# A change to a kernel

A Trainium2 kernel in raw Bass. Each change is traced through the code before it is run; then its result is given, and at the end why.

## The inputs

From the reference program:

~~~python
kernel_name = 'mk_conv_seq_d2_conv_nchw512_0d2925'
_drawn_inputs = setup_inputs
def setup_inputs(seed: int = 0):
    np.random.seed(seed)
    _w = jnp.asarray
    def _rec_inputs():
        import jax
        import jax.numpy as jnp
        _gk = jax.random.key(seed)
        x = 7.22e-05 + 1 * jax.random.normal(jax.random.fold_in(_gk, 1), (4, 512, 64, 64), jnp.float32)
        return x
    x = _rec_inputs()
    def _L0_conv_setup():
        import jax, jax.numpy as jnp
        import numpy as np
        B, C, H, W = (4, 512, 64, 64)
        CI = C // 4
        key = jax.random.key(seed)
        ks = jax.random.split(key, 9)
        s = 1.0 / np.sqrt(C)
        si = 1.0 / np.sqrt(CI)
        return {'x': jax.random.normal(ks[0], (B, C, H, W), dtype=jnp.float32), 'wq': jax.random.uniform(ks[1], (CI, C), jnp.float32, -s, s), 'bq': jax.random.uniform(ks[2], (CI,), jnp.float32, -s, s), 'wk': jax.random.uniform(ks[3], (CI, C), jnp.float32, -s, s), 'bk': jax.random.uniform(ks[4], (CI,), jnp.float32, -s, s), 'wv': jax.random.uniform(ks[5], (CI, C), jnp.float32, -s, s), 'bv': jax.random.uniform(ks[6], (CI,), jnp.float32, -s, s), 'wo': jax.random.uniform(ks[7], (C, CI), jnp.float32, -si, si), 'bo': jax.random.uniform(ks[8], (C,), jnp.float32, -si, si)}
    _L0_conv_all = _L0_conv_setup()
    _L0_conv_in = {k: v for k, v in _L0_conv_all.items() if k in ('wq', 'bq', 'wk', 'bk', 'wv', 'bv', 'wo', 'bo', )}
    del _L0_conv_all
    def _L1_conv_setup():
        import jax, jax.numpy as jnp
        import numpy as np
        CB = 4
        CD = 128
        key = jax.random.key(seed)
        kx, kw = jax.random.split(key)
        x = jax.random.normal(kx, (8, 512, 128, 128), dtype=jnp.float32)
        wc = jax.random.normal(kw, (CB, CD, CD), dtype=jnp.float32) * 0.02
        return {'x': x, 'wc': wc}
    _L1_conv_all = _L1_conv_setup()
    _L1_conv_in = {k: v for k, v in _L1_conv_all.items() if k in ('wc', )}
    del _L1_conv_all
    return {
        "x": x,
        "L0_conv_wq": _L0_conv_in["wq"],
        "L0_conv_bq": _L0_conv_in["bq"],
        "L0_conv_wk": _L0_conv_in["wk"],
        "L0_conv_bk": _L0_conv_in["bk"],
        "L0_conv_wv": _L0_conv_in["wv"],
        "L0_conv_bv": _L0_conv_in["bv"],
        "L0_conv_wo": _L0_conv_in["wo"],
        "L0_conv_bo": _L0_conv_in["bo"],
        "L1_conv_wc": _L1_conv_in["wc"],
    }
def setup_inputs(seed=0):
    import zlib
    import numpy as np
    out = dict(_drawn_inputs(seed))
    spreads = {}
    factors = {'L0_conv_bq': 4.046, 'L0_conv_bk': 8.0, 'L0_conv_bv': 3.607}
    for name, (base, spread) in spreads.items():
        noise = np.random.default_rng([zlib.crc32(name.encode()), seed]).standard_normal(out[name].shape)
        drawn = base * np.exp(spread * noise) if base else spread * noise
        out[name] = jnp.asarray(drawn.astype(out[name].dtype))
    for name, factor in factors.items():
        out[name] = (out[name] * factor).astype(out[name].dtype)
    return out
~~~

## The kernel

This version passes the check below. Parts that the changes do not touch are left out, as marked.

~~~python
import concourse.bass as bass
from concourse import mybir
from contextlib import ExitStack
def attention_conv_kernel(nc: bass.Bass, x: bass.AP, wq: bass.AP, bq: bass.AP, wk: bass.AP,
                          bk: bass.AP, wv: bass.AP, bv: bass.AP, wo: bass.AP, bo: bass.AP,
                          wc: bass.AP, out: bass.AP):
    fp32 = mybir.dt.float32
    fp32r = mybir.dt.float32r
    ALU = mybir.AluOpType
    ACT = mybir.ActivationFunctionType
    AX = mybir.AxisListType
    B, C, H, W = x.shape
    N = H * W
    P = 128
    CT = C // P
    QC = 512
    CHUNKS = N // QC
    PAIRS = N // P // 2
    PT = QC // P
    G = B * CHUNKS
    LAST = PAIRS - 1
    SPLIT = 3
    TILES = SPLIT * CHUNKS
    START = CT
    assert wq.shape[0] == P and wc.shape[1] == P and PAIRS == 2 * CHUNKS and B >= 3 and CT == PT == 4
    x_v = x.rearrange("b (c p) h w -> p b c (h w)", p=P)
    out_v = out.rearrange("b (c p) h w -> p b c (h w)", p=P)
    q_dram = [nc.dram_tensor(f"q_{part}_scratch", [G, P, QC], fp32, kind="Internal").ap()
              for part in ("hi", "lo")]
    k_dram = [nc.dram_tensor(f"k_{part}_scratch", [G, P, QC], fp32, kind="Internal").ap()
              for part in ("hi", "lo")]
    v_dram = [nc.dram_tensor(f"v_{part}_scratch", [G, P, SPLIT * P], fp32, kind="Internal").ap()
              for part in ("hi", "lo")]
    vn_dram = nc.dram_tensor("v_nat_scratch", [G, P, P], fp32, kind="Internal").ap()
    ctx = ExitStack()
    with ctx:
        def sb(name, shape, dt=fp32):
            return ctx.enter_context(nc.sbuf_tensor(name, shape, dt))
        def sem(name):
            return ctx.enter_context(nc.semaphore(name))
        wT_hi = sb("wT_hi", [P, 2, CT, P], fp32r)
        wT_lo = sb("wT_lo", [P, 2, CT, P], fp32r)
        wvT = sb("wvT", [P, CT, P])
        M_sb = sb("M_sb", [P, CT, P])
        woM_hi = sb("woM_hi", [P, CT, P], fp32r)
        woM_lo = sb("woM_lo", [P, CT, P], fp32r)
        bq_c = sb("bq_c", [P, 1])
        bk_c = sb("bk_c", [P, 1])
        bv_c = sb("bv_c", [P, 1])
        bo_c = sb("bo_c", [P, CT])
        y_bias = sb("y_bias", [P, CT])
        ident = sb("ident", [P, P])
        ones = sb("ones", [P, P])
        s_sb = sb("s_sb", [P, PAIRS, 2, QC])
        w_nat = s_sb[:, PAIRS - 2:PAIRS, :, :].rearrange("p a b n -> p (a b) n")
        wo_nat = w_nat[:, 3, :].rearrange("p (g c) -> p g c", g=CT)
        x_last = s_sb[:, 0:2, :, :].rearrange("p a b n -> p (a b) n")
        x_raw = sb("x_raw", [P, CT, QC])
        xs_hi = sb("xs_hi", [P, CT, QC], fp32r)
        xs_lo = sb("xs_lo", [P, CT, QC], fp32r)
# ... lines 61 to 69 left out
        stage_nat = sb("stage_nat", [P, P])
        even_hi = sb("even_hi", [P, 2, QC], fp32r)
        even_lo = sb("even_lo", [P, 2, QC], fp32r)
        odd_hi = sb("odd_hi", [P, QC], fp32r)
        odd_lo = sb("odd_lo", [P, QC], fp32r)
        odd_nat = sb("odd_nat", [P, 2, QC])
        max_sb = sb("max_sb", [P, 2, QC])
        max_col = sb("max_col", [P, PT])
        max_all = sb("max_all", [P, QC])
        sum_sb = sb("sum_sb", [P, QC])
        nat_sum = sb("nat_sum", [P, QC])
        warm = sb("warm", [P, 1])
# ... lines 82 to 84 left out
        def bank(name, shape):
            return ctx.enter_context(nc.psum_tensor(name, shape, fp32))
        s_ps = bank("s_ps", [P, 2, 2, QC])
        p_ps = bank("p_ps", [P, 2, QC])
        pv_ps = bank("pv_ps", [P, QC])
        w_ps = bank("w_ps", [P, QC])
# ... lines 91 to 95 left out
        maxt_ps = s_ps[:, 0, 1, :].rearrange("p (k j) -> p k j", k=PT)
        sumb_ps = s_ps[:, 1, 0, :]
        maxb_ps = s_ps[:, 1, 1, :]
        wqkv_loaded = sem("wqkv_loaded")
        b_loaded = sem("b_loaded")
        w2_loaded = sem("w2_loaded")
        consts_ready = sem("consts_ready")
        ident_zero = sem("ident_zero")
        m_ready = sem("m_ready")
        setup_ps = sem("setup_ps")
        setup_hi = sem("setup_hi")
        setup_saved = sem("setup_saved")
        x0_loaded = [sem(f"x0_loaded{n}") for n in range(CHUNKS)]
        xk_loaded = [sem(f"xk_loaded{c}") for c in range(CT)]
        xy_loaded = [sem(f"xy_loaded{c}") for c in range(CT)]
        x_last_loaded = sem("x_last_loaded")
# ... lines 112 to 118 left out
        xs_hi_done = sem("xs_hi_done")
        xs_lo_done = sem("xs_lo_done")
# ... lines 121 to 145 left out
        natsum_done = sem("natsum_done")
        pv_done = sem("pv_done")
        total_done = sem("total_done")
        sumb_ready = sem("sumb_ready")
        rsum_done = sem("rsum_done")
        a_done = sem("a_done")
        a_hi_done = sem("a_hi_done")
# ... lines 153 to 155 left out
        SETUP_STEPS = 3 + CT + 1
        LOADS2 = 2 + CT
        V_AT = 2
        V_OUT_AT = 5
        K_AT = {7: (0,), 8: (1, 2), 9: (3,)}
        K_OUT_AT = 9
        Q_AT = {11: (0,), 12: (1, 2), 13: (3,)}
        Q_OUT_AT = 13
        Y_LOAD_AT = 10
        A_AT = 3
        Y_LAST_AT = 8
        DVE_SUBS = (2, 4, 6, 10, 12, 14)
        POOL_SUBS = tuple(p for p in range(PAIRS) if p not in DVE_SUBS)
        XS_AT = 5
        NAT_LAG = 3
        def tiles(p):
            i = SPLIT * (p // 2)
            return [(i + 2, 0)] if p % 2 else [(i, 0), (i + 1, 1)]
        block = ctx.enter_context(nc.Block())
        @block.sync
        def _(sp):
            def x_part(n, c):
                return x_v[:, n // CHUNKS, c, (n % CHUNKS) * QC:(n % CHUNKS + 1) * QC]
            def load_first(n):
                sp.dma_start(s_sb[:, 2 * n:2 * n + 2, :, :].rearrange("p a b n -> p (a b) n"),
                             x_v[:, 0, :, n * QC:(n + 1) * QC]).then_inc(x0_loaded[n], 16)
            def spill_q(n):
                sp.wait_ge(q_lo_done, n + 1)
                sp.dma_start(q_dram[0][n], stage_hi[:, :].bitcast(fp32)).then_inc(q_spilled, 16)
                sp.dma_start(q_dram[1][n], stage_lo[:, :].bitcast(fp32)).then_inc(q_spilled, 16)
            def spill_k(n):
                sp.wait_ge(k_lo_done, n + 1)
                sp.dma_start(k_dram[0][n], stage_hi[:, :].bitcast(fp32)).then_inc(k_spilled, 16)
                sp.dma_start(k_dram[1][n], stage_lo[:, :].bitcast(fp32)).then_inc(k_spilled, 16)
            def spill_v(n):
                sp.wait_ge(v_lo_done, n + 1)
                sp.dma_start(v_dram[0][n], stage_hi[:, 0:SPLIT * P].bitcast(fp32)).then_inc(v_spilled, 16)
                sp.dma_start(v_dram[1][n], stage_lo[:, 0:SPLIT * P].bitcast(fp32)).then_inc(v_spilled, 16)
                sp.dma_start(vn_dram[n], stage_nat[:, :]).then_inc(v_spilled, 16)
            def load_q(m):
                sp.wait_ge(q_spilled, 32 * m)
                sp.wait_ge(s_ready, PAIRS * m)
                sp.dma_start(q_hi[:, :].bitcast(fp32), q_dram[0][m]).then_inc(q_loaded, 16)
                sp.dma_start(q_lo[:, :].bitcast(fp32), q_dram[1][m]).then_inc(q_loaded, 16)
            def reload_k(n):
                t = n % CHUNKS
                sp.wait_ge(s_ready, PAIRS * (n - t - 1) + 2 * t + 2)
                sp.wait_ge(k_spilled, 32 * (n - CHUNKS + 1))
                sp.dma_start(k_hi[:, t * QC:(t + 1) * QC].bitcast(fp32), k_dram[0][n]).then_inc(k_loaded[t], 16)
                sp.dma_start(k_lo[:, t * QC:(t + 1) * QC].bitcast(fp32), k_dram[1][n]).then_inc(k_loaded[t], 16)
            def reload_v(n):
                t = n % CHUNKS
                sp.wait_ge(pv_done, PAIRS * (n - t - 1) + 2 * t + 2)
                sp.wait_ge(v_spilled, 48 * (n - CHUNKS + 1))
                part = slice(SPLIT * t, SPLIT * (t + 1))
                sp.dma_start(v_hi[:, part, :].rearrange("p a c -> p (a c)").bitcast(fp32), v_dram[0][n])\
                  .then_inc(v_loaded[t], 16)
                sp.dma_start(v_lo[:, part, :].rearrange("p a c -> p (a c)").bitcast(fp32), v_dram[1][n])\
                  .then_inc(v_loaded[t], 16)
                sp.dma_start(v_nat[:, t, :], vn_dram[n]).then_inc(v_loaded[t], 16)
            def load_xk(g):
                n = g + CHUNKS
                for c in range(CT):
                    if g >= 2:
                        sp.wait_ge(y_stored[c], 16 * (g - 1))
                    elif g == 1:
                        sp.wait_ge(vx_ready, n)
                        sp.wait_ge(xs_lo_done, CT * (n - 1) + c + 1)
                    sp.dma_start(x_raw[:, c, :], x_part(n, c)).then_inc(xk_loaded[c], 16)
            def load_xy(m, project):
                for c in range(CT):
                    if project:
                        n = m + 1 + CHUNKS
                        sp.wait_ge(vx_ready, n + 1)
                        sp.wait_ge(xs_lo_done, CT * n + c + 1)
                    else:
                        sp.wait_ge(y_stored[c], 16 * m)
                    sp.dma_start(x_raw[:, c, :], x_part(m, c)).then_inc(xy_loaded[c], 16)
            def store(m, c, of):
                sp.wait_ge(y_saved, START + CT * m + c + 1)
                sp.dma_start(out_v[:, m // CHUNKS, c, (m % CHUNKS) * QC:(m % CHUNKS + 1) * QC],
                             of[:, c, :]).then_inc(y_stored[c], 16)
            def period(g):
                t = g % CHUNKS
                project = g < G - CHUNKS
                more = g < G - CHUNKS
                n = g + CHUNKS
                if project:
                    load_xk(g)
                for p in range(PAIRS):
                    if g and p == (Y_LOAD_AT if g < G - 1 else 0):
                        load_xy(g - 1, project)
                    if project and p == V_OUT_AT:
                        spill_v(n)
                    if project and p == K_OUT_AT:
                        spill_k(n)
                    if project and p == Q_OUT_AT:
                        spill_q(n)
                    if more and p % 2 and p < LAST and t == CHUNKS - 2:
                        reload_k(g + 2 + p // 2)
                    if more and p == K_OUT_AT and t == CHUNKS - 1:
                        reload_k(g + CHUNKS)
                    if more and p % 2 == 0 and p and t == CHUNKS - 1:
                        reload_v(g + p // 2)
                if g == G - 1:
                    sp.wait_ge(expn_done, CHUNKS * g + 1)
                    sp.dma_start(x_last, x_v[:, g // CHUNKS, :, t * QC:(t + 1) * QC])\
                      .then_inc(x_last_loaded, 16)
                if g:
                    store(g - 1, 0, x_raw)
                if g + 2 < G:
                    load_q(g + 2)
                if g:
                    for c in range(1, CT):
                        store(g - 1, c, x_raw)
                if more and t == CHUNKS - 1:
                    reload_v(g + CHUNKS)
            for i, w in enumerate((wq, wk, wv)):
                sp.dma_start(w_nat[:, i, :], w).then_inc(wqkv_loaded, 16)
            load_first(0)
            for column, bias in ((bq_c, bq), (bk_c, bk), (bv_c, bv)):
                sp.dma_start(column[:, :], bias.rearrange("(p a) -> p a", a=1)).then_inc(b_loaded, 16)
            load_first(1)
            sp.dma_start(wo_nat, wo.rearrange("(g p) c -> p g c", p=P)).then_inc(w2_loaded, 16)
            sp.dma_start(M_sb[:, :, :], wc.rearrange("g j k -> j g k")).then_inc(w2_loaded, 16)
            for i in range(CT):
                sp.dma_start(bo_c[:, i:i + 1], bo[i * P:(i + 1) * P].rearrange("(p a) -> p a", a=1))\
                  .then_inc(w2_loaded, 16)
            for n in range(2, CHUNKS - 1):
                load_first(n)
            for n in range(1, CHUNKS - 1):
                if n == CT + 1:
                    sp.wait_ge(setup_saved, SETUP_STEPS)
                    load_first(CHUNKS - 1)
                spill_q(n)
# ... lines 291 to 297 left out
                sp.wait_ge(y_stored[c], 16 * G)
        @block.tensor
        def _(pe):
            pe.wait_ge(wqkv_loaded, 16 * 3)
            pe.wait_ge(consts_ready, 2)
            for i in range(3):
                if i:
                    pe.wait_ge(setup_saved, i)
                for c in range(CT):
                    mm = pe.transpose(w_ps[:, c * P:(c + 1) * P], w_nat[:, i, c * P:(c + 1) * P],
                                      ident[:, :])
                mm.then_inc(setup_ps, 1)
            pe.wait_ge(setup_saved, 3)
            def second_weights(t):
                if t > CT:
                    return
                pe.wait_ge(m_ready, 1)
                pe.wait_ge(setup_saved, 3 + t)
                if t < CT:
                    pe.matmul(pv_ps[:, 0:P], wo_nat[:, t, :], M_sb[:, t, :], start=True, stop=True)\
                      .then_inc(setup_ps, 1)
                    return
                pe.wait_ge(b_loaded, 16 * 3)
                for i in range(CT):
                    pe.matmul(pv_ps[:, i:i + 1], woM_lo[:, i, :].bitcast(fp32), bv_c[:, :],
                              start=True, stop=False)
                    pe.matmul(pv_ps[:, i:i + 1], woM_hi[:, i, :].bitcast(fp32), bv_c[:, :],
                              start=False, stop=False)
                    mm = pe.matmul(pv_ps[:, i:i + 1], M_sb[:, i, :], bo_c[:, i:i + 1],
                                   start=False, stop=True)
                mm.then_inc(setup_ps, 1)
            def split_product(o, a_lo, a_hi, b_lo, b_hi, start, stop):
                pe.matmul(o, a_lo, b_hi, start=start, stop=False)
                pe.matmul(o, a_hi, b_lo, start=False, stop=False)
                return pe.matmul(o, a_hi, b_hi, start=False, stop=stop)
            def project_k(c, n):
                pe.wait_ge(xs_lo_done, CT * n + c + 1)
                mm = split_product(w_ps[:, :], wT_lo[:, 1, c, :], wT_hi[:, 1, c, :], xs_lo[:, c, :],
                                   xs_hi[:, c, :], start=(c == 0), stop=(c == CT - 1))
                if c == CT - 1:
                    mm.then_inc(kx_ready, 1)
            def project_q(c, n, to):
                pe.wait_ge(xs_lo_done, CT * n + c + 1)
                split_product(to, wT_lo[:, 0, c, :], wT_hi[:, 0, c, :], xs_lo[:, c, :], xs_hi[:, c, :],
                              start=(c == 0), stop=(c == CT - 1)).then_inc(xs_used, 1)
            def project_v(k, of, to):
                for c in range(CT):
                    mm = pe.matmul(to[:, k * P:(k + 1) * P], of[:, c, k * P:(k + 1) * P], wvT[:, c, :],
                                   start=(c == 0), stop=(c == CT - 1))
                if k == PT - 1:
                    mm.then_inc(vx_ready, 1)
            def scores(p, m):
                for h in range(2):
                    keys = slice((2 * p + h) * P, (2 * p + h + 1) * P)
                    mm = split_product(s_ps[:, p % 2, h, :], k_lo[:, keys], k_hi[:, keys],
                                       q_lo[:, :], q_hi[:, :], start=True, stop=True)
                mm.then_inc(s_ready, 1)
# ... lines 355 to 365 left out
            def layer2(c, m, of, to):
                pe.matmul(to, M_sb[:, c, :], of[:, c, :], start=True, stop=False)
                split_product(to, woM_lo[:, c, :], woM_hi[:, c, :], a_lo[:, :], a_hi[:, :],
                              start=False, stop=True).then_inc(y_ready, 1)
            def max_transpose(m):
                pe.wait_ge(max_folded, m + 1)
                for k in range(PT):
                    mm = pe.transpose(maxt_ps[:, k, :], max_sb[:, 0, k * P:(k + 1) * P], ident[:, :])
                mm.then_inc(maxt_ready, 1)
            def broadcast_column(to, column):
                for k in range(PT):
                    mm = pe.matmul(to[:, k * P:(k + 1) * P], column[:, k:k + 1].broadcast_to([P, P]),
                                   ident[:, :], start=True, stop=True)
                return mm
            def max_broadcast(m):
                pe.wait_ge(maxcol_done, m + 1)
                broadcast_column(maxb_ps, max_col).then_inc(maxb_ready, 1)
            def sum_broadcast(g, to=sumb_ps):
                pe.wait_ge(total_done, g + 1)
                pe.matmul(to, ones[:, :], sum_sb[:, :], start=True, stop=True).then_inc(sumb_ready, 1)
            def period(g, first=False, ahead=True, project=True, new_k=None, new_v=None):
                n = g + CHUNKS
                y = not first
# ... lines 389 to 451 left out
            def layer2_x(m, c):
                pe.matmul(y_last_ps[c], M_sb[:, c, :], x_last[:, c, :], start=True, stop=False)
            def last_period(g):
# ... lines 455 to 476 left out
                for c in range(CT):
                    split_product(y_last_ps[c], woM_lo[:, c, :], woM_hi[:, c, :], a_lo[:, :], a_hi[:, :],
                                  start=False, stop=True).then_inc(y_ready, 1)
            for n in range(CHUNKS):
                if n:
                    pe.wait_ge(k_lo_done, n)
                for c in range(CT):
                    project_k(c, n)
                if n < CHUNKS - 1:
                    if n:
                        pe.wait_ge(q_lo_done, n)
                    for c in range(CT):
                        project_q(c, n, p_ps[:, 0, :])
                if n:
                    pe.wait_ge(v_lo_done, n)
                for k in range(PT):
                    project_v(k, s_sb[:, 2 * n:2 * n + 2, :, :].rearrange("p a b n -> p (a b) n"),
                              p_ps[:, 1, :])
                second_weights(n)
                if n:
                    pe.wait_ge(k_lo_done, n)
                    for p in (2 * n - 2, 2 * n - 1):
# ... lines 499 to 525 left out
        def _(act):
            act.sem_inc(y_saved, START)
            def split_x(c, of):
                act.activation(xs_hi[:, c, :], of[:, c, :], ACT.Copy).then_inc(xs_hi_done, 1)
            def keys(n, to):
                act.wait_ge(kx_ready, n + 1)
                act.activation(to, w_ps[:, :], ACT.Identity, bias=bk_c[:, :]).then_inc(k_hi_done, 1)
            def queries(n, of, to):
                act.wait_ge(xs_used, CT * (n + 1))
                act.activation(to, of, ACT.Identity, bias=bq_c[:, :]).then_inc(q_hi_done, 1)
            def new_values(n, of, to, to_nat):
                act.wait_ge(vx_ready, n + 1)
                act.activation(to, of[:, 0:SPLIT * P], ACT.Copy).then_inc(v_hi_done, 1)
                act.activation(to_nat, of[:, SPLIT * P:QC], ACT.Copy).then_inc(v_nat_done, 1)
            def save(p, m):
                act.wait_ge(s_ready, PAIRS * m + p + 1)
                act.activation(s_sb[:, p, :, :], s_ps[:, p % 2, :, :], ACT.Copy).then_inc(s_saved, 1)
            def exp_hi(p, g, first, last=False):
                if p == 0:
                    act.wait_ge(first_sub_done, g + 1)
                if not first or p >= 2:
                    act.wait_ge(pv_done, PAIRS * g + p - 1)
                if p == 0:
                    act.activation(even_hi[:, 0, :], s_sb[:, 0, 0, :], ACT.Exp)
                if last and p in DVE_SUBS:
                    act.wait_ge(dve_sub_done, DVE_SUBS.index(p) + 1)
                elif last:
                    act.wait_ge(sub_done, PAIRS * g + POOL_SUBS.index(p) + 1)
                else:
                    act.wait_ge(sub_done, PAIRS * g + p + 1)
                if p == 0:
                    act.activation(even_hi[:, 1, :], s_sb[:, 0, 1, :], ACT.Exp)
                elif p % 2 == 0:
                    act.activation(even_hi[:, :, :], s_sb[:, p, :, :], ACT.Exp)
                else:
                    act.activation(odd_hi[:, :], s_sb[:, p, 0, :], ACT.Exp)
            def exp_whole(p, g, first):
                for i, h in tiles(p):
                    if not first or i >= 2:
# ... lines 565 to 573 left out
            def layer2(c, m, to, of):
                act.wait_ge(y_ready, CT * m + c + 1)
                act.activation(to[:, c, :], of, ACT.Gelu, bias=y_bias[:, c:c + 1]).then_inc(y_saved, 1)
            def max_copy(m):
                act.wait_ge(maxb_ready, m + 1)
                act.activation(max_all[:, :], maxb_ps, ACT.Copy).then_inc(maxb_saved, 1)
            def split_a(g):
                act.wait_ge(a_done, g + 1)
                act.activation(a_hi[:, :], rsum_all[:, :], ACT.Copy).then_inc(a_hi_done, 1)
            def period(g, first=False, ahead=True, project=True):
                n = g + CHUNKS
                y = not first
                exp_hi(0, g, first, not ahead)
                for p in range(PAIRS):
                    exp_whole(p, g, first)
                    if p == LAST:
                        break
                    if ahead:
                        act.wait_ge(exps_done, TILES * g + tiles(p)[-1][0] + 1)
                        if p % 2:
                            act.wait_ge(expn_done, CHUNKS * g + p // 2 + 1)
                        save(p, g + 1)
                    exp_hi(p + 1, g, first, not ahead)
                    if p == 0 and y:
                        split_a(g - 1)
                    if project and V_AT <= p < V_AT + CT:
                        c = p - V_AT
                        act.wait_ge(xk_loaded[c], 16 * (g + 1))
                        split_x(c, x_raw)
                    if project and p == V_OUT_AT:
                        act.wait_ge(q_spilled, 32 * (n - 1))
                        if y:
                            act.wait_ge(v_spilled, 48 * g)
                        new_values(n, w_ps, stage_hi[:, 0:SPLIT * P], stage_nat[:, :])
                    if project and p == K_OUT_AT:
                        act.wait_ge(v_spilled, 48 * (g + 1))
                        keys(n, stage_hi[:, :])
                    if project and p == Q_OUT_AT:
                        act.wait_ge(k_spilled, 32 * (g + 1))
                        queries(n, w_ps[:, :], stage_hi[:, :])
                if ahead:
                    act.wait_ge(exps_done, TILES * (g + 1))
                    act.wait_ge(expn_done, CHUNKS * (g + 1))
                    save(LAST, g + 1)
                if not ahead:
                    for c in range(CT):
                        layer2(c, g - 1, x_raw, y2_ps[c])
                    return
                if y:
                    for c in range(CT - 1):
                        layer2(c, g - 1, x_raw, y_ps[c])
                max_copy(g + 1)
                if y:
                    layer2(CT - 1, g - 1, x_raw, y_ps[CT - 1])
                act.activation(warm[:, :], ones[:, 0:1], ACT.Exp)
            act.wait_ge(b_loaded, 16 * 3)
            for n in range(CHUNKS):
                x_of = s_sb[:, 2 * n:2 * n + 2, :, :].rearrange("p a b n -> p (a b) n")
                if n == 0:
                    act.wait_ge(x0_loaded[0], 16)
                    for c in range(CT):
                        split_x(c, x_of)
                keys(n, k_hi[:, n * QC:(n + 1) * QC])
                if n == 0:
                    queries(0, p_ps[:, 0, :], q_hi[:, :])
                elif n < CHUNKS - 1:
# ... lines 640 to 642 left out
                if n < CHUNKS - 1:
                    act.wait_ge(x0_loaded[n + 1], 16)
                    for c in range(CT):
                        split_x(c, s_sb[:, 2 * n + 2:2 * n + 4, :, :].rearrange("p a b n -> p (a b) n"))
# ... lines 647 to 665 left out
        @block.gpsimd
        def _(pool):
            pool.memset(ones[:, :], 1.0).then_inc(consts_ready, 1)
            pool.memset(ident[:, :], 0.0).then_inc(ident_zero, 1)
            pool.wait_ge(ident_zero, 1)
            pool.affine_select(out=ident[:, :], in_=ident[:, :], compare_op=ALU.not_equal, fill=1.0,
                               base=0, pattern=[[-1, P]], channel_multiplier=1).then_inc(consts_ready, 1)
            def split_x(c, n, of):
                pool.wait_ge(xs_hi_done, CT * n + c + 1)
                pool.tensor_tensor(xs_lo[:, c, :], of[:, c, :], xs_hi[:, c, :].bitcast(fp32),
                                   ALU.subtract).then_inc(xs_lo_done, 1)
            def split_a(g):
                pool.wait_ge(a_hi_done, g + 1)
                pool.tensor_tensor(a_lo[:, :], rsum_all[:, :], a_hi[:, :].bitcast(fp32),
                                   ALU.subtract).then_inc(a_lo_done, 1)
            def native_sum(p, g):
                k = p // 2
                pool.wait_ge(expn_done, CHUNKS * g + k + 1)
                if k == 0:
                    pool.tensor_tensor(nat_sum[:, :], odd_nat[:, k % 2, :], ones[:, 0:1].broadcast_to([P, QC]), ALU.mult)\
                        .then_inc(natsum_done, 1)
                else:
                    pool.wait_ge(natsum_done, CHUNKS * g + k)
                    pool.tensor_tensor(nat_sum[:, :], odd_nat[:, k % 2, :], nat_sum[:, :], ALU.add)\
                        .then_inc(natsum_done, 1)
            def period(g, first=False, project=True, last=False):
                n = g + CHUNKS
                pool.wait_ge(maxb_saved, g + 1)
                for p in range(PAIRS):
                    if last and p in DVE_SUBS:
                        pass
                    elif p == 0:
                        for h, done in ((0, first_sub_done), (1, sub_done)):
                            pool.tensor_tensor(s_sb[:, 0, h, :], s_sb[:, 0, h, :], max_all[:, :],
                                               ALU.subtract).then_inc(done, 1)
                    else:
                        pool.tensor_tensor(s_sb[:, p, :, :], s_sb[:, p, :, :],
                                           max_all[:, None, :].broadcast_to([P, 2, QC]), ALU.subtract)\
                            .then_inc(sub_done, 1)
                    if p == A_AT and not first:
                        split_a(g - 1)
                    if project and XS_AT <= p < XS_AT + CT:
                        split_x(p - XS_AT, n, x_raw)
                    if p > NAT_LAG and (p - NAT_LAG) % 2:
                        if p - NAT_LAG == 1 and not first:
                            pool.wait_ge(total_done, g)
                        native_sum(p - NAT_LAG, g)
                native_sum(LAST - 2, g)
                native_sum(LAST, g)
            for n in range(CHUNKS):
                for c in range(CT):
                    split_x(c, n, s_sb[:, 2 * n:2 * n + 2, :, :].rearrange("p a b n -> p (a b) n"))
            period(0, first=True)
            with pool.Fori(1, G - CHUNKS) as g:
                period(g)
            with pool.Fori(G - CHUNKS, G - 1) as g:
                period(g, project=False)
            period(G - 1, project=False, last=True)
        @block.vector
        def _(dve):
            dve.wait_ge(consts_ready, 2)
            for i in range(3):
                dve.wait_ge(setup_ps, i + 1)
                if i == 2:
                    dve.tensor_copy(wvT[:, :, :].rearrange("p c o -> p (c o)"), w_ps[:, :])\
                       .then_inc(setup_saved, 1)
                    continue
                hi = wT_hi[:, i, :, :].rearrange("p c o -> p (c o)")
                dve.tensor_copy(hi, w_ps[:, :]).then_inc(setup_hi, 1)
                dve.wait_ge(setup_hi, i + 1)
                dve.tensor_tensor(wT_lo[:, i, :, :].rearrange("p c o -> p (c o)"), w_ps[:, :],
                                  hi.bitcast(fp32), ALU.subtract).then_inc(setup_saved, 1)
            dve.wait_ge(b_loaded, 16 * 3)
            def second_weights(t):
                if t == 0:
                    dve.wait_ge(w2_loaded, 16 * LOADS2)
                    for i in range(CT):
                        add = dve.tensor_tensor(M_sb[:, i, :], M_sb[:, i, :], ident[:, :], ALU.add)
                    add.then_inc(m_ready, 1)
                if t > CT:
                    return
                dve.wait_ge(setup_ps, 4 + t)
                if t == CT:
                    dve.tensor_copy(y_bias[:, :], pv_ps[:, 0:CT]).then_inc(setup_saved, 1)
                    return
                dve.tensor_copy(woM_hi[:, t, :], pv_ps[:, 0:P]).then_inc(setup_hi, 1)
                dve.wait_ge(setup_hi, 3 + t)
                dve.tensor_tensor(woM_lo[:, t, :], pv_ps[:, 0:P], woM_hi[:, t, :].bitcast(fp32),
                                  ALU.subtract).then_inc(setup_saved, 1)
            def keys(n, hi, lo):
                dve.wait_ge(k_hi_done, n + 1)
                dve.scalar_tensor_tensor(out=lo, in0=w_ps[:, :], scalar=bk_c[:, :], in1=hi.bitcast(fp32),
                                         op0=ALU.add, op1=ALU.subtract).then_inc(k_lo_done, 1)
            def queries(n, of, hi, lo):
                dve.wait_ge(q_hi_done, n + 1)
                dve.scalar_tensor_tensor(out=lo, in0=of, scalar=bq_c[:, :], in1=hi.bitcast(fp32),
                                         op0=ALU.add, op1=ALU.subtract).then_inc(q_lo_done, 1)
            def new_values(n, of, hi, lo):
                dve.wait_ge(v_hi_done, n + 1)
                dve.wait_ge(v_nat_done, n + 1)
                dve.tensor_tensor(lo, of[:, 0:SPLIT * P], hi.bitcast(fp32), ALU.subtract)\
                   .then_inc(v_lo_done, 1)
            def running_max(p, m):
                dve.wait_ge(s_saved, PAIRS * m + p + 1)
                if p == 0:
                    dve.tensor_copy(max_sb[:, :, :], s_ps[:, 0, :, :]).then_inc(max_done, 1)
                else:
                    dve.wait_ge(max_done, PAIRS * m + p)
                    dve.tensor_tensor(max_sb[:, :, :], s_ps[:, p % 2, :, :], max_sb[:, :, :], ALU.max)\
                       .then_inc(max_done, 1)
            def fold_max(m):
                dve.wait_ge(max_done, PAIRS * (m + 1))
                dve.tensor_tensor(max_sb[:, 0, :], max_sb[:, 0, :], max_sb[:, 1, :], ALU.max)\
                   .then_inc(max_folded, 1)
            def max_columns(m):
                dve.wait_ge(maxt_ready, m + 1)
                dve.tensor_reduce(max_col[:, :], maxt_ps, AX.X, ALU.max).then_inc(maxcol_done, 1)
            def rest_of_split(p, i, h, g):
                lo, hi = (odd_lo[:, :], odd_hi[:, :]) if p % 2 else (even_lo[:, h, :], even_hi[:, h, :])
                dve.wait_ge(exps_done, TILES * g + i + 1)
                dve.tensor_tensor(lo, p_ps[:, i % 2, :], hi.bitcast(fp32), ALU.subtract)\
                   .then_inc(p_lo_done, 1)
            def running_sum(i, g):
                if i == 0:
                    dve.tensor_copy(sum_sb[:, :], p_ps[:, 0, :]).then_inc(sums_done, 1)
                else:
                    dve.wait_ge(sums_done, TILES * g + i)
                    dve.tensor_tensor(sum_sb[:, :], p_ps[:, i % 2, :], sum_sb[:, :], ALU.add)\
                       .then_inc(sums_done, 1)
            def total(g):
                dve.wait_ge(sums_done, TILES * (g + 1))
                dve.wait_ge(natsum_done, CHUNKS * (g + 1))
                dve.tensor_tensor(sum_sb[:, :], sum_sb[:, :], nat_sum[:, :], ALU.add)\
                   .then_inc(total_done, 1)
            def reciprocal(g, of):
                dve.wait_ge(sumb_ready, g + 1)
                dve.reciprocal(rsum_all[:, :], of).then_inc(rsum_done, 1)
            def normalise(g, first):
                dve.wait_ge(rsum_done, g + 1)
                dve.wait_ge(pv_done, PAIRS * (g + 1))
                dve.tensor_tensor(rsum_all[:, :], pv_ps[:, :], rsum_all[:, :], ALU.mult).then_inc(a_done, 1)
            def subtract(p):
                dve.tensor_tensor(s_sb[:, p, :, :], s_sb[:, p, :, :],
                                  maxb_ps[:, None, :].broadcast_to([P, 2, QC]), ALU.subtract)\
                   .then_inc(dve_sub_done, 1)
            def period(g, first=False, ahead=True, project=True):
                n = g + CHUNKS
                if not ahead:
                    dve.wait_ge(maxb_saved, g + 1)
                for p in range(PAIRS):
                    if not ahead and p + 2 in DVE_SUBS:
                        subtract(p + 2)
                    if p and ahead:
                        running_max(p - 1, g + 1)
                    if project and p - 1 == V_OUT_AT:
                        new_values(n, w_ps, stage_hi[:, 0:SPLIT * P], stage_lo[:, 0:SPLIT * P])
                    if project and p - 1 == K_OUT_AT:
                        keys(n, stage_hi[:, :], stage_lo[:, :])
                    if project and p - 1 == Q_OUT_AT:
                        queries(n, w_ps[:, :], stage_hi[:, :], stage_lo[:, :])
                    for i, h in tiles(p):
                        rest_of_split(p, i, h, g)
                        running_sum(i, g)
                if ahead:
                    running_max(LAST, g + 1)
                    fold_max(g + 1)
                total(g)
                if ahead:
                    max_columns(g + 1)
                if not first:
                    dve.wait_ge(a_lo_done, g)
                reciprocal(g, sumb_ps if ahead else sumb_last_ps)
                normalise(g, first)
            for n in range(CHUNKS):
# ... lines 840 to 844 left out
                part = slice(SPLIT * n, SPLIT * (n + 1))
                new_values(n, p_ps[:, 1, :], v_hi[:, part, :].rearrange("p a c -> p (a c)"),
                           v_lo[:, part, :].rearrange("p a c -> p (a c)"))
                second_weights(n)
                if n:
                    running_max(2 * n - 2, 0)
                    running_max(2 * n - 1, 0)
# ... lines 852 to 865 left out
_INS = ["x", "L0_conv_wq", "L0_conv_bq", "L0_conv_wk", "L0_conv_bk", "L0_conv_wv", "L0_conv_bv",
        "L0_conv_wo", "L0_conv_bo", "L1_conv_wc"]
def kernel(**inputs):
# ... lines 869 to 874 left out
    for name in _INS:
        a = _np.ascontiguousarray(inputs[name])
        arrays[f"in_{name}_dram"] = a
        args.append(nc.dram_tensor(f"in_{name}_dram", a.shape, _mybir.dt.from_np(a.dtype),
                                   kind="ExternalInput").ap())
    shape = tuple(inputs["x"].shape)
    out = nc.dram_tensor("out_dram", shape, _mybir.dt.float32, kind="ExternalOutput").ap()
# ... lines 882 to 885 left out
~~~

## The check

Each version is built for the chip and then run in the instruction-level simulator with its race detector on. The run must end, and the outputs must be finite and agree with the reference within bounds. A version can fail by a data race, a semaphore race, a deadlock, NaN or inf, wrong values, a read of memory that it has not written, or a refusal by the build. The simulator fills memory that was never written with NaN and refuses most reads of bytes that still belong to an earlier tile. The race detector takes semaphore waits and drains, with what follows from them, as order. Queue order serves between TensorE's matmuls and transposes, except in the row-tile case below; on another engine it does not order a compute instruction's write after an earlier compute instruction's read, whatever the distance. It also counts as data races, when nothing orders them, two engines on one PSUM bank and 32-partition quadrant, reads included; two matmuls from different row tiles of one tiling mode into one bank and quadrant; and two Pool instructions in which different Q7 cores both read or both write the same 16 partitions, the cores being counted from each operand's start partition. A wait on an engine's compute instruction covers its earlier compute instructions. Most reads of SBUF or PSUM bytes last written under another tensor's name are refused, padding included.

## Change 1, to the kernel above

~~~diff
--- before.py
+++ after.py
@@ -50,7 +50,8 @@
         bo_c = sb("bo_c", [P, CT])
         y_bias = sb("y_bias", [P, CT])
         ident = sb("ident", [P, P])
-        ones = sb("ones", [P, P])
+        ones = sb("ones", [P, 1])
+        ones_r = sb("ones_r", [P, P], fp32r)
         s_sb = sb("s_sb", [P, PAIRS, 2, QC])
         w_nat = s_sb[:, PAIRS - 2:PAIRS, :, :].rearrange("p a b n -> p (a b) n")
         wo_nat = w_nat[:, 3, :].rearrange("p (g c) -> p g c", g=CT)
@@ -70,6 +71,7 @@
         stage_nat = sb("stage_nat", [P, P])
         even_hi = sb("even_hi", [P, 2, QC], fp32r)
         even_lo = sb("even_lo", [P, 2, QC], fp32r)
+        sum_hi, sum_lo = even_hi[:, 0, :], even_lo[:, 0, :]
         odd_hi = sb("odd_hi", [P, QC], fp32r)
         odd_lo = sb("odd_lo", [P, QC], fp32r)
         odd_nat = sb("odd_nat", [P, 2, QC])
@@ -96,7 +98,7 @@
         maxt_ps = s_ps[:, 0, 1, :].rearrange("p (k j) -> p k j", k=PT)
         sumb_ps = s_ps[:, 1, 0, :]
         maxb_ps = s_ps[:, 1, 1, :]
-        wqkv_loaded = sem("wqkv_loaded")
+        w_loaded = [sem(f"w_loaded{i}") for i in range(3)]
         b_loaded = sem("b_loaded")
         w2_loaded = sem("w2_loaded")
         consts_ready = sem("consts_ready")
@@ -105,6 +107,8 @@
         setup_ps = sem("setup_ps")
         setup_hi = sem("setup_hi")
         setup_saved = sem("setup_saved")
+        x00_loaded = [sem(f"x00_loaded{c}") for c in range(CT)]
+        x0_lo_done = sem("x0_lo_done")
         x0_loaded = [sem(f"x0_loaded{n}") for n in range(CHUNKS)]
         xk_loaded = [sem(f"xk_loaded{c}") for c in range(CT)]
         xy_loaded = [sem(f"xy_loaded{c}") for c in range(CT)]
@@ -146,6 +150,8 @@
         natsum_done = sem("natsum_done")
         pv_done = sem("pv_done")
         total_done = sem("total_done")
+        total_hi_done = sem("total_hi_done")
+        total_lo_done = sem("total_lo_done")
         sumb_ready = sem("sumb_ready")
         rsum_done = sem("rsum_done")
         a_done = sem("a_done")
@@ -242,6 +248,8 @@
                 n = g + CHUNKS
                 if project:
                     load_xk(g)
+                if t == 0 and g:
+                    reload_v(g - 1 + CHUNKS)
                 for p in range(PAIRS):
                     if g and p == (Y_LOAD_AT if g < G - 1 else 0):
                         load_xy(g - 1, project)
@@ -268,12 +276,18 @@
                 if g:
                     for c in range(1, CT):
                         store(g - 1, c, x_raw)
-                if more and t == CHUNKS - 1:
-                    reload_v(g + CHUNKS)
-            for i, w in enumerate((wq, wk, wv)):
-                sp.dma_start(w_nat[:, i, :], w).then_inc(wqkv_loaded, 16)
-            load_first(0)
-            for column, bias in ((bq_c, bq), (bk_c, bk), (bv_c, bv)):
+            def load_weights(i, w):
+                sp.dma_start(w_nat[:, i, :], w).then_inc(w_loaded[i], 16)
+            def load_first_part(c):
+                sp.dma_start(s_sb[:, c // 2, c % 2, :], x_v[:, 0, c, 0:QC]).then_inc(x00_loaded[c], 16)
+            load_weights(1, wk)
+            load_first_part(0)
+            load_first_part(1)
+            load_weights(0, wq)
+            load_first_part(2)
+            load_first_part(3)
+            load_weights(2, wv)
+            for column, bias in ((bk_c, bk), (bq_c, bq), (bv_c, bv)):
                 sp.dma_start(column[:, :], bias.rearrange("(p a) -> p a", a=1)).then_inc(b_loaded, 16)
             load_first(1)
             sp.dma_start(wo_nat, wo.rearrange("(g p) c -> p g c", p=P)).then_inc(w2_loaded, 16)
@@ -298,16 +312,14 @@
                 sp.wait_ge(y_stored[c], 16 * G)
         @block.tensor
         def _(pe):
-            pe.wait_ge(wqkv_loaded, 16 * 3)
-            pe.wait_ge(consts_ready, 2)
-            for i in range(3):
-                if i:
-                    pe.wait_ge(setup_saved, i)
+            for i, to in ((1, w_ps[:, :]), (0, p_ps[:, 0, :]), (2, p_ps[:, 1, :])):
+                pe.wait_ge(w_loaded[i], 16)
+                if i == 1:
+                    pe.wait_ge(consts_ready, 3)
                 for c in range(CT):
-                    mm = pe.transpose(w_ps[:, c * P:(c + 1) * P], w_nat[:, i, c * P:(c + 1) * P],
+                    mm = pe.transpose(to[:, c * P:(c + 1) * P], w_nat[:, i, c * P:(c + 1) * P],
                                       ident[:, :])
                 mm.then_inc(setup_ps, 1)
-            pe.wait_ge(setup_saved, 3)
             def second_weights(t):
                 if t > CT:
                     return
@@ -330,14 +342,25 @@
                 pe.matmul(o, a_lo, b_hi, start=start, stop=False)
                 pe.matmul(o, a_hi, b_lo, start=False, stop=False)
                 return pe.matmul(o, a_hi, b_hi, start=False, stop=stop)
-            def project_k(c, n):
-                pe.wait_ge(xs_lo_done, CT * n + c + 1)
+            def wait_x0(c):
+                if c % 2:
+                    pe.wait_ge(x0_lo_done, c // 2 + 1)
+                else:
+                    pe.wait_ge(xs_lo_done, c // 2 + 1)
+            def project_k(c, n, start=False):
+                if start:
+                    wait_x0(c)
+                else:
+                    pe.wait_ge(xs_lo_done, CT * n + c + 1)
                 mm = split_product(w_ps[:, :], wT_lo[:, 1, c, :], wT_hi[:, 1, c, :], xs_lo[:, c, :],
                                    xs_hi[:, c, :], start=(c == 0), stop=(c == CT - 1))
                 if c == CT - 1:
                     mm.then_inc(kx_ready, 1)
-            def project_q(c, n, to):
-                pe.wait_ge(xs_lo_done, CT * n + c + 1)
+            def project_q(c, n, to, start=False):
+                if start:
+                    wait_x0(c)
+                else:
+                    pe.wait_ge(xs_lo_done, CT * n + c + 1)
                 split_product(to, wT_lo[:, 0, c, :], wT_hi[:, 0, c, :], xs_lo[:, c, :], xs_hi[:, c, :],
                               start=(c == 0), stop=(c == CT - 1)).then_inc(xs_used, 1)
             def project_v(k, of, to):
@@ -381,8 +404,9 @@
                 pe.wait_ge(maxcol_done, m + 1)
                 broadcast_column(maxb_ps, max_col).then_inc(maxb_ready, 1)
             def sum_broadcast(g, to=sumb_ps):
-                pe.wait_ge(total_done, g + 1)
-                pe.matmul(to, ones[:, :], sum_sb[:, :], start=True, stop=True).then_inc(sumb_ready, 1)
+                pe.wait_ge(total_lo_done, g + 1)
+                pe.matmul(to, ones_r[:, :], sum_lo, start=True, stop=False)
+                pe.matmul(to, ones_r[:, :], sum_hi, start=False, stop=True).then_inc(sumb_ready, 1)
             def period(g, first=False, ahead=True, project=True, new_k=None, new_v=None):
                 n = g + CHUNKS
                 y = not first
@@ -480,19 +504,26 @@
             for n in range(CHUNKS):
                 if n:
                     pe.wait_ge(k_lo_done, n)
+                else:
+                    pe.wait_ge(setup_saved, 1)
                 for c in range(CT):
-                    project_k(c, n)
+                    project_k(c, n, start=(n == 0))
                 if n < CHUNKS - 1:
                     if n:
                         pe.wait_ge(q_lo_done, n)
+                    else:
+                        pe.wait_ge(setup_saved, 2)
                     for c in range(CT):
-                        project_q(c, n, p_ps[:, 0, :])
+                        project_q(c, n, p_ps[:, 0, :], start=(n == 0))
                 if n:
                     pe.wait_ge(v_lo_done, n)
+                else:
+                    pe.wait_ge(setup_saved, 3)
                 for k in range(PT):
                     project_v(k, s_sb[:, 2 * n:2 * n + 2, :, :].rearrange("p a b n -> p (a b) n"),
                               p_ps[:, 1, :])
-                second_weights(n)
+                if n:
+                    second_weights(n - 1)
                 if n:
                     pe.wait_ge(k_lo_done, n)
                     for p in (2 * n - 2, 2 * n - 1):
@@ -546,6 +577,8 @@
                 if not first or p >= 2:
                     act.wait_ge(pv_done, PAIRS * g + p - 1)
                 if p == 0:
+                    if not first:
+                        act.wait_ge(sumb_ready, g)
                     act.activation(even_hi[:, 0, :], s_sb[:, 0, 0, :], ACT.Exp)
                 if last and p in DVE_SUBS:
                     act.wait_ge(dve_sub_done, DVE_SUBS.index(p) + 1)
@@ -625,14 +658,16 @@
                 max_copy(g + 1)
                 if y:
                     layer2(CT - 1, g - 1, x_raw, y_ps[CT - 1])
-                act.activation(warm[:, :], ones[:, 0:1], ACT.Exp)
-            act.wait_ge(b_loaded, 16 * 3)
+                act.activation(warm[:, :], ones[:, :], ACT.Exp)
+            act.wait_ge(consts_ready, 1)
+            act.activation(warm[:, :], ones[:, :], ACT.Exp)
             for n in range(CHUNKS):
                 x_of = s_sb[:, 2 * n:2 * n + 2, :, :].rearrange("p a b n -> p (a b) n")
                 if n == 0:
-                    act.wait_ge(x0_loaded[0], 16)
                     for c in range(CT):
+                        act.wait_ge(x00_loaded[c], 16)
                         split_x(c, x_of)
+                    act.wait_ge(b_loaded, 16 * 3)
                 keys(n, k_hi[:, n * QC:(n + 1) * QC])
                 if n == 0:
                     queries(0, p_ps[:, 0, :], q_hi[:, :])
@@ -666,6 +701,7 @@
         @block.gpsimd
         def _(pool):
             pool.memset(ones[:, :], 1.0).then_inc(consts_ready, 1)
+            pool.memset(ones_r[:, :].bitcast(fp32), 1.0).then_inc(consts_ready, 1)
             pool.memset(ident[:, :], 0.0).then_inc(ident_zero, 1)
             pool.wait_ge(ident_zero, 1)
             pool.affine_select(out=ident[:, :], in_=ident[:, :], compare_op=ALU.not_equal, fill=1.0,
@@ -682,7 +718,7 @@
                 k = p // 2
                 pool.wait_ge(expn_done, CHUNKS * g + k + 1)
                 if k == 0:
-                    pool.tensor_tensor(nat_sum[:, :], odd_nat[:, k % 2, :], ones[:, 0:1].broadcast_to([P, QC]), ALU.mult)\
+                    pool.tensor_tensor(nat_sum[:, :], odd_nat[:, k % 2, :], ones[:, :].broadcast_to([P, QC]), ALU.mult)\
                         .then_inc(natsum_done, 1)
                 else:
                     pool.wait_ge(natsum_done, CHUNKS * g + k)
@@ -712,7 +748,11 @@
                         native_sum(p - NAT_LAG, g)
                 native_sum(LAST - 2, g)
                 native_sum(LAST, g)
-            for n in range(CHUNKS):
+            for c in range(0, CT, 2):
+                split_x(c, 0, s_sb[:, 0:2, :, :].rearrange("p a b n -> p (a b) n"))
+            pool.wait_ge(x0_lo_done, CT // 2)
+            pool.sem_inc(xs_lo_done, CT // 2)
+            for n in range(1, CHUNKS):
                 for c in range(CT):
                     split_x(c, n, s_sb[:, 2 * n:2 * n + 2, :, :].rearrange("p a b n -> p (a b) n"))
             period(0, first=True)
@@ -723,25 +763,32 @@
             period(G - 1, project=False, last=True)
         @block.vector
         def _(dve):
-            dve.wait_ge(consts_ready, 2)
-            for i in range(3):
-                dve.wait_ge(setup_ps, i + 1)
-                if i == 2:
-                    dve.tensor_copy(wvT[:, :, :].rearrange("p c o -> p (c o)"), w_ps[:, :])\
-                       .then_inc(setup_saved, 1)
-                    continue
+            dve.wait_ge(consts_ready, 3)
+            def first_weights(i, of, step):
+                dve.wait_ge(setup_ps, step + 1)
                 hi = wT_hi[:, i, :, :].rearrange("p c o -> p (c o)")
-                dve.tensor_copy(hi, w_ps[:, :]).then_inc(setup_hi, 1)
-                dve.wait_ge(setup_hi, i + 1)
-                dve.tensor_tensor(wT_lo[:, i, :, :].rearrange("p c o -> p (c o)"), w_ps[:, :],
+                dve.tensor_copy(hi, of).then_inc(setup_hi, 1)
+                dve.wait_ge(setup_hi, step + 1)
+                dve.tensor_tensor(wT_lo[:, i, :, :].rearrange("p c o -> p (c o)"), of,
                                   hi.bitcast(fp32), ALU.subtract).then_inc(setup_saved, 1)
+            def split_x0(c):
+                dve.wait_ge(xs_hi_done, c + 1)
+                dve.tensor_tensor(xs_lo[:, c, :], s_sb[:, c // 2, c % 2, :], xs_hi[:, c, :].bitcast(fp32),
+                                  ALU.subtract).then_inc(x0_lo_done, 1)
+            first_weights(1, w_ps[:, :], 0)
+            first_weights(0, p_ps[:, 0, :], 1)
+            split_x0(1)
+            split_x0(3)
+            dve.wait_ge(setup_ps, 3)
+            dve.tensor_copy(wvT[:, :, :].rearrange("p c o -> p (c o)"), p_ps[:, 1, :])\
+               .then_inc(setup_saved, 1)
             dve.wait_ge(b_loaded, 16 * 3)
+            def second_bias():
+                dve.wait_ge(w2_loaded, 16 * LOADS2)
+                for i in range(CT):
+                    add = dve.tensor_tensor(M_sb[:, i, :], M_sb[:, i, :], ident[:, :], ALU.add)
+                add.then_inc(m_ready, 1)
             def second_weights(t):
-                if t == 0:
-                    dve.wait_ge(w2_loaded, 16 * LOADS2)
-                    for i in range(CT):
-                        add = dve.tensor_tensor(M_sb[:, i, :], M_sb[:, i, :], ident[:, :], ALU.add)
-                    add.then_inc(m_ready, 1)
                 if t > CT:
                     return
                 dve.wait_ge(setup_ps, 4 + t)
@@ -797,6 +844,13 @@
                 dve.wait_ge(natsum_done, CHUNKS * (g + 1))
                 dve.tensor_tensor(sum_sb[:, :], sum_sb[:, :], nat_sum[:, :], ALU.add)\
                    .then_inc(total_done, 1)
+            def split_sum(g):
+                dve.wait_ge(total_done, g + 1)
+                dve.wait_ge(pv_done, PAIRS * g + LAST)
+                dve.tensor_copy(sum_hi, sum_sb[:, :]).then_inc(total_hi_done, 1)
+                dve.wait_ge(total_hi_done, g + 1)
+                dve.tensor_tensor(sum_lo, sum_sb[:, :], sum_hi.bitcast(fp32), ALU.subtract)\
+                   .then_inc(total_lo_done, 1)
             def reciprocal(g, of):
                 dve.wait_ge(sumb_ready, g + 1)
                 dve.reciprocal(rsum_all[:, :], of).then_inc(rsum_done, 1)
@@ -832,6 +886,7 @@
                 total(g)
                 if ahead:
                     max_columns(g + 1)
+                split_sum(g)
                 if not first:
                     dve.wait_ge(a_lo_done, g)
                 reciprocal(g, sumb_ps if ahead else sumb_last_ps)
@@ -845,7 +900,10 @@
                 part = slice(SPLIT * n, SPLIT * (n + 1))
                 new_values(n, p_ps[:, 1, :], v_hi[:, part, :].rearrange("p a c -> p (a c)"),
                            v_lo[:, part, :].rearrange("p a c -> p (a c)"))
-                second_weights(n)
+                if n == 0:
+                    second_bias()
+                else:
+                    second_weights(n - 1)
                 if n:
                     running_max(2 * n - 2, 0)
                     running_max(2 * n - 1, 0)
~~~

### Trace

1. Hunks in order.
- `ones` shrinks to [P,1]; `ones_r` [P,P] fp32r is new.
- `sum_hi`, `sum_lo` alias `even_hi[:,0,:]`, `even_lo[:,0,:]`.
- Semaphores: `w_loaded[3]`, `x00_loaded[4]`, `x0_lo_done`, `total_hi_done`, `total_lo_done`.
- SP: the t=7 `reload_v` moves to the start of the next period; the first weight and x loads are split.
- PE: transposes go to `w_ps`, `p_ps[0]`, `p_ps[1]`; `wait_x0`; the sum broadcast becomes two fp32r matmuls; `second_weights` is one trip later.
- ACT: a `sumb_ready` wait in `exp_hi`, an early warm Exp, per-tile x waits, the `b_loaded` wait moved.
- Pool: `ones_r` memset; even tiles only for n=0, then `sem_inc(xs_lo_done, 2)`.
- DVE: `first_weights`, `split_x0`, `second_bias`, `split_sum`.

2. Constants. `consts_ready` goes 1 (`ones`), 2 (`ones_r`), 3 (`ident`), all from Pool. ACT waits for 1 and reads `ones`. PE and DVE wait for 3. Printed uses of `ones` are [P,1] reads, so the smaller shape serves. `ones_r` is written under its own name through `bitcast(fp32)` with 1.0, exact in any rounding, and `q_hi` is also filled through a bitcast. Space grows by a few bytes. Nine semaphores are added net; 256 exist.

3. First weights. PE transposes wk to `w_ps` (setup_ps 1), wq to `p_ps[:,0,:]` (2), wv to `p_ps[:,1,:]` (3), three different banks. Can PE overwrite a bank that DVE still reads? `project_k(0)` waits `setup_saved` 1, incremented by the lo subtraction, the last reader of `w_ps`. `project_q(0)` waits 2, `project_v(0)` waits 3, the wvT copy. The i indices match: i=1 is wk and `project_k` uses `wT[:,1]`. `setup_hi` runs 1, 2, then `second_weights(0)` makes it 3 and waits 3+0. The counts agree.

4. First x chunk. `s_sb[:, c//2, c%2, :]` is tile c of `x_of`. ACT waits `x00_loaded[c]`, then splits; `xs_hi_done` reaches 1..4. Pool takes c=0 (wait 1) and c=2 (wait 3). DVE takes c=1 (wait 2) and c=3 (wait 4). PE: c=0 wants `xs_lo_done` 1, c=1 wants `x0_lo_done` 1, c=2 wants 2, c=3 wants `x0_lo_done` 2. Each increment belongs to the tile named. For n=1, PE wants 4+c+1=5, from 2+2+1.

5. Can `pool.sem_inc(xs_lo_done, 2)` satisfy PE's wait for 2 before Pool's c=2 subtraction lands? It follows `wait_ge(x0_lo_done, 2)`, which comes from DVE and says nothing of Pool's own subtraction. The Trainium skill's PSUM page warns that a sequencer-only increment can fire while an earlier engine instruction is still in flight. If this `sem_inc` is of that class, PE could read `xs_lo[:,2,:]` early on silicon. The check's rule counts a wait on an engine's instruction as covering that engine's earlier ones, and all increments of `xs_lo_done` come from Pool, in the order tt(0), tt(2), `sem_inc`. Under that rule the wait covers tt(2). How the builder lowers `sem_inc` is not shown, so this stays a residual risk.

6. Reuse of `xs_hi` for chunk 1. ACT's `queries(0)` waits `xs_used` 4, after PE read all tiles; PE had waited for both Pool and DVE splits, which are the other readers. `save(0,0)` into `s_sb` waits for `s_ready` from PE, which follows the same waits, so DVE's reads of `s_sb[:,0,1]` and `[:,1,1]` are ordered before it.

7. Biases and loads. ACT waits `b_loaded` 48 before `keys(0)`; DVE waits 48 before its own keys. `x0_loaded[0]` loses its increment and its printed wait together; lines 640-642 and 647-665 are left out. `second_bias` waits `w2_loaded` 96 and runs in DVE's n=0 trip; PE's first `second_weights(0)` is in n=1 and waits `m_ready`.

8. Shift of `second_weights`. Trips n=1..5 do t=0..4. PE n=1 waits `setup_saved` 3, DVE waits `setup_ps` 4. At n=5, t=4: `setup_ps` 8, `setup_saved` 8. SP issues `spill_q(1..4)`, then waits for 8, then `load_first(7)`. Is there a cycle? Reaching 8 needs projections, queries and values of n=5; stage buffers need at most the spills of q 1..4, already issued. `x0_loaded[7]` is wanted by ACT only in trip 6. No cycle. `load_first(7)` overwrites `w_nat` and `wo_nat` after their last readers. PE's later use of `pv_ps` comes after its n=7 wait for `v_lo_done` 7, issued by DVE after the y_bias copy of trip 5.

9. `reload_v`. Old g=7,15,23 called it with n=g+8. New g=8,16,24 call it with n=g+7: 15, 23, 31, the same chunks. For g=8: `pv_done` ≥ 16·7+16=128, all pairs of periods 0..7; `v_spilled` ≥ 48·8, spilled in periods 0..7. It stands after `load_xk(8)`, whose `y_stored` 112 wait concerns stores of m up to 6, issued by period 7's end. At g=24 `load_xk` is absent. PE needs this block near pair 14 of the period, so no cycle appears.

10. `split_sum` writes the even buffers. Is pair 14 finished? It waits `pv_done` ≥ 16g+15: pairs 0..14, the last even pair. g=0: 15; g=31: 511. Pair 15 uses odd buffers. DVE's own earlier read of `even_hi` precedes `p_lo_done`, hence that `pv_done`. The lo subtraction waits `total_hi_done` g+1 before reading `sum_hi`.

11. Next period's writers. ACT writes `even_hi[:,0,:]` in `exp_hi(0,g)` after `sumb_ready` ≥ g, which the second matmul of period g-1 increments, after both reads. DVE writes `even_lo[:,0,:]` only after `reciprocal(g-1)` waited `sumb_ready` g. That wait also covers its reads of `sum_sb` before `running_sum(0)` overwrites it.

12. Numbers. `ones_r` with lo (start) then hi (stop) gives column sums of hi+lo in one group, a full 512-column bank. Operands are both fp32r in SBUF, like the other split products. The result is close to fp32.

13. PE order. `split_sum` stands after `max_columns(g+1)`, so PE must issue `max_transpose` before `sum_broadcast`, with pair 14's product before it too. It must also not place the broadcast behind work that needs the next period's first exp. Those lines (389-451, 455-476) are left out; the printed ones show no cycle, and `sumb_ps` sits in the bank that must be free before scores of an odd pair.

14. Weighing. Every traced count, bank and alias closes. The riskiest new access is the write of `sum_hi` over `even_hi[:,0,:]`, closed by `dve.wait_ge(pv_done, PAIRS * g + LAST)` and by ACT's `sumb_ready` wait. Residual risks are the Pool `sem_inc` of step 5 and the unseen PE order. The forecast is that it passes.

Verdict before the run: it passes the check (chance of passing: 72 in 100).

### Result

The version failed with a semaphore race.

~~~text
SemaphoreRace: Pool (I-7381) increments semaphore 158:xs_lo_done from 2 to 4 and is not ordered after PE (I-1491)'s wait for it >= 1, which can be met by Pool (I-7377) (incremented it to 1) and also by this update: on hardware the wait may pass after either.
~~~

## Trying a fix

Step 5 found this as a residual risk: I-7381 is `pool.sem_inc(xs_lo_done, CT // 2)`, raising semaphore 158 from 2 to 4, and I-7377 is Pool's c=0 subtraction. PE's wait is I-1491. Pool must first wait for both its counted subtractions.

~~~diff
--- before.py
+++ after.py
@@ -752,4 +752,5 @@
                 split_x(c, 0, s_sb[:, 0:2, :, :].rearrange("p a b n -> p (a b) n"))
             pool.wait_ge(x0_lo_done, CT // 2)
+            pool.wait_ge(xs_lo_done, CT // 2)
             pool.sem_inc(xs_lo_done, CT // 2)
             for n in range(1, CHUNKS):
~~~

The new wait for 2 orders `sem_inc` after both Pool subtractions, hence after every increment that PE's waits for 1 and 2 count. It cannot deadlock: those subtractions are already issued and need only `xs_hi_done` 1 and 3 from ACT. Counts stay 2, 4, 5. The left-out order of PE's `max_transpose` and `sum_broadcast` could still hide a second fault, but a pass is more likely. Chance of passing: 85 in 100.

The patched version passed the check.

The run confirms that ordering the bump after Pool's own two subtractions removes the race, and that the left-out PE order hides no second fault that the check finds; the patched version was not run on a chip. It cures the fault and gives up no printed overlap: Pool's next split waits `xs_hi_done` 5, behind ACT's `xs_used` 4. "Pool must first wait" is too strong: `xs_used` at `CT` there, after PE's waits, would also do.

## Why change 1 failed

An increment that a wait did not count but that could help to meet it is safe only when ordered after that wait or after the increments it counted. The Trainium skill's PSUM page lists semaphore operations as sequencer instructions, which wait only for dispatch. So a chip is exposed: with c=0 done and c=2 in flight, 1+2=3 passes PE's wait for 2. Before change 1, printed code raised `xs_lo_done` only in `split_x`.

The trace in hindsight. Step 5 found the place, then closed it wrongly: "Under that rule the wait covers tt(2)". It assumed that all increments arrive as tt(0), tt(2), `sem_inc`, and stretched the cover of an engine instruction to a bare semaphore operation. The PSUM page it cited lists semaphore operations as sequencer instructions, which settles the class that the step left open. It asked only about PE's wait for 2 and did not test the wait for 1. Writing 0+2 >= 1 and 1+2 >= 2 shows that the bump can help to meet both.

Step 4 checked "2+2+1" for chunk 1 and said that each increment belongs to the tile named, leaving out that the bump belongs to no tile yet can meet the chunk 0 waits. Step 6 leaned on the same assumption: "PE had waited for both Pool and DVE splits" does not follow where the bump can meet PE's waits, so ACT's reuse of `xs_hi` was not shown to come after Pool's reads. Step 14 then kept this as a residual risk and named `sum_hi` as the riskiest access. Its "Every traced count, bank and alias closes" was false for `xs_lo_done`. The patched version leaves the counts of step 4 as they were and adds only the missing order. The counts of step 2, nine semaphores net, and of step 10, 15 and 511 for `pv_done`, hold.

To carry over. When a bare `sem_inc` is added to pad a counter that engine instructions also raise, test every wait that does not count the bump but that the bump could help to meet: the bump must be ordered after that wait or after the increments that the wait counts. A wait on another engine's semaphore does not by itself order it after its own engine's work.
